# A change to a kernel

A Trainium2 kernel in raw Bass. Each change is traced through the code before it is run; then its result is given, and at the end why.

## The inputs

From the reference program:

~~~python
kernel_name = 'mk_hybrid_d2_jaxref_r8_6f8600'
~~~

The reference program's inputs, by name, type and shape:

~~~text
L0_attn_a_hidden_states: float32 [4, 512, 256]
L0_attn_a_W_qkv: float32 [256, 6144]
L0_attn_a_conv_w: float32 [6144, 1, 4]
L0_attn_a_W_z: float32 [256, 2048]
L0_attn_a_W_b: float32 [256, 16]
L0_attn_a_W_a: float32 [256, 16]
L0_attn_a_dt_bias: float32 [16]
L0_attn_a_A_log: float32 [16]
L0_attn_a_norm_weight: float32 [128]
L0_attn_a_W_out: float32 [2048, 256]
L0_attn_b_A_log: float32 [256, 16]
L0_attn_b_D: float32 [256]
L0_attn_b_W_x: float32 [96, 256]
L0_attn_b_W_dt: float32 [256, 64]
L0_attn_b_b_dt: float32 [256]
L0_ffn_router_w: float32 [256, 8]
L0_ffn_gate_w: float32 [8, 256, 256]
L0_ffn_up_w: float32 [8, 256, 256]
L0_ffn_down_w: float32 [8, 256, 256]
L0_ffn_shared_gate_w: float32 [256, 256]
L0_ffn_shared_up_w: float32 [256, 256]
L0_ffn_shared_down_w: float32 [256, 256]
L1_attn_a_global_tokens: float32 [1, 16, 256]
L1_attn_a_ln_scale: float32 [256]
L1_attn_a_ln_bias: float32 [256]
L1_attn_a_Wq: float32 [256, 256]
L1_attn_a_Wk: float32 [256, 256]
L1_attn_a_Wv: float32 [256, 256]
L1_attn_a_Wo: float32 [256, 256]
L1_attn_b_wq: float32 [256, 256]
L1_attn_b_wk: float32 [256, 256]
L1_attn_b_wv: float32 [256, 256]
L1_attn_b_wo: float32 [256, 256]
L1_attn_b_bo: float32 [256]
L1_ffn_gate_w: float32 [256, 32]
L1_ffn_w_gate: float32 [32, 256, 96]
L1_ffn_w_up: float32 [32, 256, 96]
L1_ffn_w_down: float32 [32, 96, 256]
~~~

## The kernel

This version passes the check below. Parts that the changes do not touch are left out, as marked.

~~~python
from collections import namedtuple
from contextlib import ExitStack, contextmanager
import concourse.bass as bass
from concourse import mybir
from concourse.alu_op_type import AluOpType as ALU
ACT = mybir.ActivationFunctionType
F32 = mybir.dt.float32
F32R = mybir.dt.float32r
BF16 = mybir.dt.bfloat16
U8 = mybir.dt.uint8
U32 = mybir.dt.uint32
AX_X = mybir.AxisListType.X
# ... lines 13 to 16 left out
P = 128
BATCH, SEQ, D = 4, 512, 256
TOKENS = BATCH * SEQ
TILES = TOKENS // P
BT = SEQ // P
KD = D // P
BANK = 512
NEG = -1.0e30
@contextmanager
def signals(nc, names):
    with ExitStack() as st:
        sems = {n: st.enter_context(nc.semaphore(n)) for n in names.split()}
        yield named(**sems)
        for s in sems.values():
            nc.sync.sem_clear(s)
        nc.all_engine_barrier()
# ... lines 33 to 39 left out
    def settle(self, n=None):
        if self.n:
            self.eng.wait_ge(self.sem, self.n if n is None else n)
def make_constants(nc, mem, sb):
    c = Constants()
    c.ident = sb("ident", [P, P], F32)
# ... lines 46 to 78 left out
def layer_norm(nc, sb_in, c, psum, src, normed, normed_t, scale_bias=None, parts=None, aside=None):
# ... lines 80 to 85 left out
        more, also = aside or ("", None)
        s = st.enter_context(signals(nc, "dve_step var_ready std_ready scales_ready even_ready odd_ready turned copied high_ready " + more))
        block = st.enter_context(nc.Block())
# ... lines 89 to 170 left out
def load_input(nc, c, x, zeros, src, slots):
    QB, G = 80, 16
# ... lines 173 to 175 left out
    with signals(nc, "loaded cleared zeroed pool_step") as s, nc.Block() as block:
# ... lines 177 to 180 left out
        def _(pool):
# ... lines 182 to 196 left out
            for j in range(7):
# ... lines 198 to 200 left out
                step(nc.gpsimd.affine_select(out=own, in_=own, compare_op=ALU.is_ge, fill=NEG, base=-G,
                                             pattern=[[-1, n]], channel_multiplier=1))
                step.settle()
                step(nc.gpsimd.affine_select(out=own, in_=own, compare_op=ALU.is_ge, fill=NEG, base=G + 31,
                                             pattern=[[1, n]], channel_multiplier=-1))
                step.settle()
                if j == 0:
                    step(nc.gpsimd.affine_select(out=own, in_=own, compare_op=ALU.is_ge, fill=NEG, base=-G - 31,
                                                 pattern=[[0, n]], channel_multiplier=1))
                    step.settle()
                step(nc.gpsimd.affine_select(out=own, in_=own, compare_op=ALU.is_ge, fill=NEG, base=P - 2,
                                             pattern=[[0, n]], channel_multiplier=-1))
                step.settle()
            step(nc.gpsimd.affine_select(out=mask_t[:, :], in_=mask_t[:, :], compare_op=ALU.is_ge, fill=0.0, base=-G,
                                         pattern=[[0, SEQ]], channel_multiplier=1))
# ... lines 216 to 240 left out
def experts_top1(nc, c, psum, x, normed, w, moved, turn):
    E, NB = 8, TOKENS // BANK
    SLOTS = TILES + E - 1
    EARLY = 3
    ALL = KD * 512 + 2 * D
    BY_POOL = 4
    I32 = mybir.dt.int32
    with ExitStack() as st:
        def sb(name, shape, dt):
            return st.enter_context(nc.sbuf_tensor(f"{name}{nc.next_id()}", shape, dt))
        tokens = [sb("tokens" + a, [P, KD, TOKENS], F32R) for a in "hl"]
        raw = sb("raw", [P, 2, ALL], F32)
        parts = [sb("experts" + a, [P, E + 1, ALL], F32R) for a in "hl"]
        router = sb("router", [P, KD, E], F32)
        router_p = sb("router_p", [P, KD, 2, E], F32R)
# ... lines 256 to 261 left out
        chosen_b = sb("chosen_b", [P, TILES, E], BF16)
# ... lines 263 to 274 left out
        product = sb("product", [P, BANK], F32)
# ... lines 276 to 283 left out
        def part(a, i):
# ... lines 285 to 306 left out
        layer_norm(nc, sb, c, psum, x, normed, None, parts=tokens,
                   aside=("router_in even_in odd_in pool_step", first_experts))
        with signals(nc, "even_in odd_in high_ready pool_low dve_low dve_step logits_ready max_ready exp_ready "
# ... lines 310 to 365 left out
            def _(pe):
# ... lines 367 to 375 left out
                def up(u):
# ... lines 377 to 379 left out
                    cols = slice(n * BANK, (n + 1) * BANK)
# ... lines 381 to 388 left out
                def down(n):
# ... lines 390 to 399 left out
                    mm.then_inc(s.down_ready, 1)
# ... lines 401 to 408 left out
                def counts():
                    pe.wait_ge(s.chosen_ready, 1)
# ... lines 411 to 420 left out
                    mm.then_inc(s.count_ready, 1)
                shared(0, EARLY, counts)
                pe.wait_ge(s.added, EARLY)
# ... lines 424 to 437 left out
                def chosen(a, j, lo, hi):
                    return parts[a][:, bass.ds(names_now[j], 1), lo:hi].rearrange("p a n -> p (a n)")
                def gate_up(j):
                    pe.wait_ge(s.x_ready, j + 1)
                    if j >= 2:
                        pe.wait_ge(s.product_ready, j - 1)
# ... lines 444 to 449 left out
                def turn_hidden(j):
                    pe.wait_ge(s.product_ready, j + 1)
# ... lines 452 to 482 left out
            def _(act):
                def high(i):
                    if i >= 2:
                        act.wait_ge(s.odd_in if i % 2 else s.even_in, 16 * (i // 2))
                    nc.scalar.activation(part(0, i), raw[:, i % 2, :], ACT.Copy).then_inc(s.high_ready, 1)
                def gated(u):
                    act.wait_ge(s.up_ready, u + 1)
                    if u >= 2:
                        act.wait_ge(s.hidden_ready, u - 1)
# ... lines 492 to 494 left out
                act.wait_ge(s.max_ready, 1)
                nc.scalar.activation(score[:, :], score[:, :], ACT.Exp, scale=-1.0).then_inc(s.exp_ready, 1)
# ... lines 497 to 514 left out
                for j in range(SLOTS + 2):
                    if j + 1 < SLOTS:
                        x_high(j + 1)
                    if j < SLOTS:
                        act.wait_ge(s.gate_up_ready, j + 1)
                        if j >= 2:
                            act.wait_ge(s.product_ready, j - 1)
                        nc.scalar.activation(silu[:, j % 2, 0:D], psum[:, j % 2, 0:D], ACT.Silu)\
                            .then_inc(s.silu_ready, 1)
# ... lines 524 to 539 left out
            def _(dve):
                step = Chain(dve, s.dve_step)
                dve.wait_ge(s.logits_ready, 1)
# ... lines 543 to 550 left out
                nc.vector.tensor_copy(score[:, :], top[:, :, 0]).then_inc(s.max_ready, 1)
# ... lines 552 to 556 left out
                nc.vector.tensor_tensor(chosen_b[:, :, :], names[:, None, :].to_broadcast([P, TILES, E]),
                                        index_f[:, :, None].to_broadcast([P, TILES, E]), ALU.is_equal)\
                    .then_inc(s.chosen_ready, 1)
                dve.wait_ge(s.exp_ready, 1)
# ... lines 561 to 567 left out
                dve.wait_ge(s.count_ready, 1)
                dve.wait_ge(s.chosen_ready, 1)
# ... lines 570 to 599 left out
                def hidden(u):
                    n, f = divmod(u, 2)
                    dve.wait_ge(s.gated, u + 1)
                    if n >= 1:
                        dve.wait_ge(s.down_ready, n)
                    if u >= 1:
                        dve.wait_ge(s.hidden_ready, u)
                    step(nc.vector.tensor_tensor(product[:, :], silu[:, u % 2, :], psum[:, 2 + u % 2, :], ALU.mult))
                    step.settle()
                    step(nc.vector.tensor_copy(work[0][:, f, :], product[:, :]))
                    step.settle()
                    nc.vector.tensor_tensor(work[1][:, f, :], product[:, :], work[0][:, f, :], ALU.subtract)\
                        .then_inc(s.hidden_ready, 1)
                def add(n):
                    dve.wait_ge(s.down_ready, n + 1)
                    for k in range(2):
                        xm = x[:, 4 * n + 2 * k:4 * n + 2 * k + 2, :].rearrange("p m d -> p (m d)")
                        ins = nc.vector.tensor_tensor(xm, psum[:, 4 + 2 * (n % 2) + k, :], xm, ALU.add)
                    ins.then_inc(s.added, 1)
                def low(i):
                    dve.wait_ge(s.high_ready, i)
                    nc.vector.tensor_tensor(part(1, i), raw[:, i % 2, :], part(0, i), ALU.subtract)\
                        .then_inc(s.dve_low, 1)
                for u in range(2 * EARLY):
# ... lines 624 to 626 left out
                    if u >= 2 and BY_POOL + u - 1 <= E:
                        low(BY_POOL + u - 1)
                add(EARLY - 1)
                for i in range(BY_POOL + 2 * EARLY - 1, E + 1):
                    low(i)
                def x_low(j):
                    dve.wait_ge(s.x_high, j + 1)
                    nc.vector.tensor_tensor(x_parts[1][:, j % 2, :], psum[:, 2 + j % 2, 0:D], x_parts[0][:, j % 2, :],
                                            ALU.subtract).then_inc(s.x_ready, 1)
                x_low(0)
                for j in range(SLOTS + 1):
                    if j + 1 < SLOTS:
                        x_low(j + 1)
                    if j < SLOTS:
                        dve.wait_ge(s.silu_ready, j + 1)
                        if j >= 2:
                            dve.wait_ge(s.h_turned, j - 1)
                        nc.vector.tensor_tensor(product[:, (j % 2) * D:(j % 2 + 1) * D], silu[:, j % 2, 0:D],
                                                psum[:, j % 2, D:2 * D], ALU.mult).then_inc(s.product_ready, 1)
                    if j >= 1:
                        k = j - 1
                        dve.wait_ge(s.h_high, k + 1)
                        nc.vector.tensor_tensor(h_parts[1][:, k % 2, :], psum[:, 4 + k % 2, 0:D],
                                                h_parts[0][:, k % 2, :], ALU.subtract).then_inc(s.h_ready, 1)
# ... lines 651 to 655 left out
                for g in range(4):
                    dve.wait_ge(back[g], 64 * (turn + 1))
                    if g >= EARLY:
                        dve.wait_ge(s.added, g + 1)
# ... lines 660 to 663 left out
def experts_top8(nc, c, psum, x, normed, w):
    E, I, NB = 32, 96, TOKENS // BANK
    TOP_K = 8
    CAPACITY = 2 * (TOKENS * TOP_K // E)
    GROUPS, PER = 4, 6
    GC = PER * P
    UNITS = GROUPS * NB * PER
    with ExitStack() as st:
        def sb(name, shape, dt):
            return st.enter_context(nc.sbuf_tensor(f"{name}{nc.next_id()}", shape, dt))
        router = sb("router", [P, KD, E], F32)
        router_p = sb("router_p", [P, KD, 2, E], F32R)
        negmax = sb("negmax", [P, TILES], F32)
        prob = sb("prob", [P, TILES, E], F32)
        logits = sb("logits", [P, TILES, E], F32)
        top = sb("top", [P, TILES, 8], F32)
        total = sb("total", [P, TILES], F32)
        rest = logits
# ... lines 682 to 688 stand in the diff
                                for name in ("gate", "up", "down"))
# ... lines 690 to 697 stand in the diff
                src = (w.gate, w.up)[k].rearrange("(q p) c -> p q c", p=P)[:, :, g * GC:(g + 1) * GC]
                to = raw[:, i % 2, :].rearrange("p (q c) -> p q c", q=KD)
            else:
                src = w.down.rearrange("(t p) c -> p t c", p=P)[:, g * PER:(g + 1) * PER, :]
                to = raw[:, i % 2, :].rearrange("p (t c) -> p t c", c=D)
            sp.dma_start(to, src).then_inc(sem, 16)
        def part_of(i):
            g, k = divmod(i, 3)
            return [t[:, g % 2, :] for t in (gate_p, up_p, down_p)[k]]
        def first_pieces(s, block):
            @block.sync
            def _(sp):
# ... lines 710 to 774 stand in the diff
                for m in range(TILES):
                    at = m % 8 * 2 * E
                    for t, n in ((0, 2 * E), (1, E)):
                        for q in range(KD):
                            mm = nc.tensor.matmul(psum[:, 4 + m // 8, at:at + n], tokens[t][:, q, m * P:(m + 1) * P],
                                                  router_p[:, q, 0:n // E, :].rearrange("p a e -> p (a e)"),
                                                  start=(t == 0 and q == 0), stop=(t == 1 and q == KD - 1),
                                                  skip_group_check=True)
# ... lines 783 to 790 stand in the diff
                    for part, bank in ((gate_p, u % 2), (up_p, 2 + u % 2)):
                        for i, (a, r) in enumerate(PARTS):
                            for q in range(KD):
                                mm = nc.tensor.matmul(psum[:, bank, :],
                                                      part[a][:, g % 2, q * GC + t * P:q * GC + (t + 1) * P],
# ... lines 796 to 811 stand in the diff
                    for k in range(4):
                        for i, (a, r) in enumerate(PARTS):
                            mm = nc.tensor.matmul(psum[:, 6 + k // 2, (k % 2) * D:(k % 2 + 1) * D],
                                                  hidden[a][:, u % 2, k * P:(k + 1) * P],
                                                  down_p[r][:, g % 2, t * D:(t + 1) * D],
                                                  start=(t == 0 and i == 0 and k % 2 == 0),
                                                  stop=(t == PER - 1 and i == 2), skip_group_check=True)
                    mm.then_inc(s.down_ready, 1)
                up(0)
                up(1)
                pe.wait_ge(s.chosen_ready, 1)
                nc.tensor.matmul(psum[:, 5, :], c.before_b[:, :], chosen_b[:, :, :].rearrange("p m e -> p (m e)"),
                                 start=True, stop=False, skip_group_check=True)
                for m in range(TILES - 1):
                    n = TILES - 1 - m
                    mm = nc.tensor.matmul(psum[:, 5, (m + 1) * E:].rearrange("p (n e) -> p n e", e=E),
# ... lines 828 to 845 stand in the diff
                act.wait_ge(s.max_ready, 1)
                nc.scalar.activation(prob[:, :, :], logits[:, :, :], ACT.Exp).then_inc(s.exp_ready, 1)
                def gate(u):
                    act.wait_ge(s.up_ready, u + 1)
                    if u >= 2:
                        act.wait_ge(s.product_ready, u - 1)
# ... lines 852 to 861 stand in the diff
            def _(dve):
                step = Chain(dve, s.dve_step)
                dve.wait_ge(s.logits_ready, 1)
                sides = psum[:, 4:6, :].rearrange("p b (m a e) -> p (b m) a e", a=2, e=E)
                step(nc.vector.tensor_copy(logits[:, :, :], sides[:, :, 1, :]))
                step.settle()
                step(nc.vector.tensor_tensor(logits[:, :, :], sides[:, :, 0, :], logits[:, :, :], ALU.add))
                step.settle()
                step(nc.vector.tensor_reduce(negmax[:, :], logits[:, :, :], AX_X, ALU.max))
                step.settle()
                nc.vector.tensor_tensor(logits[:, :, :], logits[:, :, :], negmax[:, :, None].to_broadcast([P, TILES, E]),
                                        ALU.subtract).then_inc(s.max_ready, 1)
                dve.wait_ge(s.exp_ready, 1)
                for m in range(TILES):
                    step(nc.vector.max(top[:, m, :], prob[:, m, :]))
                step.settle()
                step(nc.vector.tensor_reduce(total[:, :], top[:, :, :], AX_X, ALU.add))
                for m in range(TILES):
# ... lines 880 to 904 stand in the diff
                    if v >= NB:
                        dve.wait_ge(s.added, v - NB + 1)
                    for k in range(2):
                        xm = x[:, 4 * n + 2 * k:4 * n + 2 * k + 2, :].rearrange("p m d -> p (m d)")
                        ins = nc.vector.tensor_tensor(xm, psum[:, 6 + k, :], xm, ALU.add)
# ... lines 910 to 923 stand in the diff
                    nc.vector.tensor_tensor(hidden[1][:, u % 2, :], now, hidden[0][:, u % 2, :], ALU.subtract)\
                        .then_inc(s.hidden_ready, 1)
                    if u % PER == 0 and u > 0:
                        add(u // PER - 1)
                add(GROUPS * NB - 1)
def selective_scan(nc, c, psum, x, normed, w):
    N, R = 16, 64
    WIDE = KD * BANK
    UNITS = BATCH * N
    BY_POOL = 4
    with ExitStack() as st:
        def sb(name, shape, dt=F32):
            return st.enter_context(nc.sbuf_tensor(f"{name}{nc.next_id()}", shape, dt))
        normed_t = sb("normed_t", [P, KD, TOKENS])
        wx = sb("wx", [P, KD, P])
        wdt = sb("wdt", [R, D])
        a_log = sb("a_log", [P, KD, N])
        a_neg = sb("a_neg", [P, KD, N])
        d_col = sb("d_col", [P, KD])
        b_dt = sb("b_dt", [P, KD])
        pick = sb("pick", [P, 2 * N, P], F32R)
        both = sb("both", [P, 2, BANK], F32R)
# ... lines 946 to 957 left out
        def weights(s, block):
            @block.sync
            def _(sp):
                by_dim = w.x_t.rearrange("(k p) r -> p k r", p=P)
                sp.dma_start(wx[:, :, 0:R + 2 * N], by_dim).then_inc(s.loaded, 16)
                sp.dma_start(wx[:, :, R + 2 * N:P], by_dim[:, :, R:R + 2 * N]).then_inc(s.loaded, 16)
# ... lines 964 to 970 left out
            def _(pool):
                step = Chain(pool, s.pool_step)
                ones = drive[:, :, :].rearrange("p a i -> p (a i)")[:, 0:N * P].rearrange("p (n i) -> p n i", i=P)
                step(nc.gpsimd.memset(both[0:R, :, :].bitcast(F32), 0.0))
                step(nc.gpsimd.memset(decay[:, :, BANK:BANK + 1], 0.0))
                for part in range(2):
                    step(nc.gpsimd.memset(ones, 0.0))
                    for first in (R, R + 2 * N):
                        step.settle()
                        step(nc.gpsimd.affine_select(out=ones, in_=ones, compare_op=ALU.not_equal, fill=1.0,
                                                     base=-first - N * part, pattern=[[-1, N], [0, P]],
                                                     channel_multiplier=1))
                    step.settle()
                    step(nc.gpsimd.tensor_copy(pick[:, N * part:N * (part + 1), :], ones))
                    step.settle()
        layer_norm(nc, sb, c, psum, x, normed, normed_t, aside=("loaded pool_step", weights))
# ... lines 987 to 996 left out
        with signals(nc, "neg_ready xp_psum dt_ready high_ready both_ready pre_psum sides_ready exp_done log_done sum_ready "
# ... lines 998 to 1005 left out
            def _(pe):
                def project(b):
                    if b > 1:
                        pe.wait_ge(s.added, 2 * (b - 1))
# ... lines 1010 to 1021 left out
                def spread_b(g):
                    if g >= 1:
                        pe.wait_ge(s.b_out, g)
                    if g % N == 0:
                        pe.wait_ge(s.both_ready, g // N + 1)
# ... lines 1027 to 1033 left out
                def turn(b):
                    pe.wait_ge(s.y_ready, KD * (b + 1))
                    if b > 0:
                        pe.wait_ge(s.added, 2 * b)
# ... lines 1038 to 1072 left out
            def _(act):
                nc.scalar.activation(a_neg[:, :, :], a_log[:, :, :], ACT.Exp).then_inc(s.neg_ready, 1)
                act.wait_ge(s.neg_ready, 1)
                nc.scalar.activation(a_neg[:, :, :], a_neg[:, :, :], ACT.Copy, scale=-1.0).then_inc(s.neg_ready, 1)
                def split(b):
# ... lines 1078 to 1082 left out
                    nc.scalar.activation(dt_in[:, :], psum[0:R, y_bank(b, 0), :], ACT.Copy).then_inc(s.dt_ready, 1)
                def sides(b):
# ... lines 1085 to 1087 left out
                    for k in range(KD):
                        now = slice(k * BANK, (k + 1) * BANK)
                        nc.scalar.activation(mag[:, now], psum[:, y_bank(b, k), :], ACT.Abs, bias=b_dt[:, k:k + 1])
                        ins = nc.scalar.activation(above[:, now], psum[:, y_bank(b, k), :], ACT.Relu,
                                                   bias=b_dt[:, k:k + 1])
                    ins.then_inc(s.sides_ready, 1)
# ... lines 1094 to 1097 left out
                def b_out(g):
# ... lines 1099 to 1101 left out
                    nc.scalar.activation(b_row[:, g % 4, :], psum[:, 0, :], ACT.Copy).then_inc(s.b_out, 1)
                def c_out(g):
# ... lines 1104 to 1106 left out
                    nc.scalar.activation(c_row[:, :], psum[:, 1 + g % 2, :], ACT.Copy).then_inc(s.c_out, 1)
# ... lines 1108 to 1137 left out
            def _(pool):
                def steps_out(b):
                    pool.wait_ge(s.log_done, b + 1)
                    if b > 1:
                        pool.wait_ge(s.decay_ready, N * (b - 1))
                    nc.gpsimd.tensor_tensor(delta[:, b % 2, :], above[:, :], mag[:, :], ALU.add).then_inc(s.sum_ready, 1)
                    pool.wait_ge(s.sum_ready, b + 1)
                    if b > 1:
                        pool.wait_ge(s.drive_ready, N * (b - 1))
# ... lines 1147 to 1178 left out
            def _(dve):
                def rest(b):
                    dve.wait_ge(s.high_ready, b + 1)
                    nc.vector.tensor_tensor(both[R + 2 * N:P, b % 2, :], psum[R + 2 * N:P, y_bank(b, 0), :],
                                            both[R + 2 * N:P, b % 2, :], ALU.subtract).then_inc(s.both_ready, 1)
# ... lines 1184 to 1198 left out
                def y_out(b):
                    dve.wait_ge(s.summed, N * (b + 1))
# ... lines 1201 to 1226 left out
def attention(nc, c, psum, x, normed_t, w, windowed):
    H, DH, G, WINDOW = 16, 16, 16, 32
    HG = 4
    NG = H // HG
    side = WINDOW + G
    with ExitStack() as st:
        def sb(name, shape, dt):
            return st.enter_context(nc.sbuf_tensor(f"{name}{nc.next_id()}", shape, dt))
# ... lines 1235 to 1246 left out
        prob = sb("prob", [P, 2, HG, BANK], F32)
# ... lines 1248 to 1299 left out
        with nc.Fori(0, BATCH) as b:
            with signals(nc, "x_ready side_ready proj_psum proj_ready scored topped dve_step exped scaled "
# ... lines 1302 to 1319 left out
                def job_psum(n):
                    to, rows, cols, _, _ = jobs[n]
# ... lines 1322 to 1502 left out
    UNITS = BATCH * H
# ... lines 1504 to 1508 left out
        def sb(name, shape, dt=F32):
            return st.enter_context(nc.sbuf_tensor(f"{name}{nc.next_id()}", shape, dt))
# ... lines 1511 to 1549 left out
        layer_norm(nc, sb, c, psum, x, normed, None, parts=tokens,
                   aside=("q_in k_in v_in o_in bo_in pool_step", weights))
# ... lines 1552 to 1608 left out
                def spread(b, g):
                    if b > 0:
                        sp.wait_ge(s.turned_last, H * (b - 1) + 4 * g + 4)
                    sp.wait_ge(q_out[g // 2], 32 * (b + 1))
                    sp.wait_ge(k_out[g // 2], 32 * (b + 1))
                    for a in range(2):
                        for to, src in ((qs[:, a, :, :], w.stack_q), (ks[:, :, :], w.stack_k)):
                            rows = src[g // 2, :, :, :]
                            rows = bass.AP(tensor=rows.tensor, offset=rows.offset + (64 * a + 2 * (g % 2)) * BANK,
                                           ap=[[4 * BANK, DH], [P * BANK, 4], [1, 2 * BANK]])
                            sp.dma_start(to[64 * a:64 * a + 64, 2 * g:2 * g + 2, :].rearrange("p j n -> p (j n)")
                                         .bitcast(F32), rows).then_inc(group_in[g], 16)
# ... lines 1621 to 1924 left out
        def sb(name, shape):
            return st.enter_context(nc.sbuf_tensor(f"{name}{nc.next_id()}", shape, F32))
# ... lines 1927 to 1935 left out
        more, also = aside
        s = st.enter_context(signals(nc, "dve_step var_ready std_ready var2_ready std2_ready scales_ready even_ready odd_ready shift_ready "
                                         "turned full_ready high_ready low_ready scale_in " + more))
        block = st.enter_context(nc.Block())
# ... lines 1940 to 2015 left out
def attention_window(nc, c, psum, x, normed, w):
    H, DH, G, PAIRS = 16, 16, 16, 8
    QB, NB = 80, 7
# ... lines 2019 to 2023 left out
    UNITS = BATCH * H
# ... lines 2025 to 2029 left out
        def sb(name, shape, dt=F32):
            return st.enter_context(nc.sbuf_tensor(f"{name}{nc.next_id()}", shape, dt))
# ... lines 2032 to 2165 left out
                def spread(b, g):
                    if b > 0:
                        sp.wait_ge(s.turned_s, H * (b - 1) + 4 * g + 4)
                    sp.wait_ge(q_out[g // 2], 32 * (b + 1))
                    sp.wait_ge(k_out[g // 2], 48 * (b + 1))
                    for a in range(2):
                        for to, src, row in ((qs[:, a, 2 * g:2 * g + 2, :].rearrange("p j n -> p (j n)"), w.stack_q, QW),
                                             (ks[:, 2 * g:2 * g + 2, :, :].rearrange("p j b n -> p (j b n)"), w.stack_k,
                                              NB * P)):
                            rows = src[g // 2]
                            rows = bass.AP(tensor=rows.tensor, offset=rows.offset + (64 * a + 2 * (g % 2)) * row,
                                           ap=[[4 * row, DH], [P * row, 4], [1, 2 * row]])
                            sp.dma_start(to[64 * a:64 * a + 64, :].bitcast(F32), rows).then_inc(group_in[g], 16)
# ... lines 2179 to 2463 left out
def gated_delta(nc, c, psum, x, normed, w):
    H, DK, TAPS = 16, 128, 4
    LEVELS = (4, 5, 6)
    SMALL = 16
# ... lines 2468 to 2473 left out
    with ExitStack() as st:
        def sb(name, shape, dt):
            return st.enter_context(nc.sbuf_tensor(name, shape, dt))
# ... lines 2477 to 2686 left out
        UNITS = 3 * BATCH
# ... lines 2688 to 2730 left out
        with signals(nc, NAMES) as s, nc.Block() as block:
# ... lines 2732 to 3085 left out
            def _(act):
# ... lines 3087 to 3113 left out
                for h in HEADS:
# ... lines 3115 to 3128 left out
                    for g in CH:
                        for b in range(BATCH):
                            m = b * BT + g
                            ins = nc.scalar.activation(decay[:, g, b, :], log_rows[:, b, g * P:(g + 1) * P],
# ... lines 3133 to 3138 left out
                    nc.scalar.activation(packed(corners, 2), quarter(lower, 2), ACT.Copy).then_inc(s.corners_ready, 1)
                    for g in CH:
                        act.wait_ge(s.k_turned, NCHUNK * h + g + 1)
                        for b in range(BATCH):
                            ins = nc.scalar.activation(k_end[:, g, b, :], psum[:, 2 * g, b * P:(b + 1) * P], ACT.Copy,
                                                       scale=column(to_end[:, :], g)[:, b:b + 1])
                        ins.then_inc(s.k_ready, 1)
# ... lines 3146 to 3150 left out
                    nc.scalar.activation(quarter(inv_t, 2), packed(swapped, 2), ACT.Copy).then_inc(s.side_block, 1)
                    if h + 1 < H:
                        last_tap(h + 1, 0)
                    for n in range(len(LEVELS)):
                        rows = rows_of(n)
                        for j in range(2):
# ... lines 3157 to 3161 left out
                            nc.scalar.activation(halves[0:rows, 2 * j:2 * j + 2, :, :]
                                                 .rearrange("p g b i -> p (g b i)"), psum[0:rows, 2 * j, :], ACT.Copy).then_inc(s.half_ready, 1)
# ... lines 3164 to 3190 left out
            def _(dve):
                step = Chain(dve, s.dve_step)
                def other_taps(h, u):
                    dve.wait_ge(s.tap_done, UNITS * h + u + 1)
                    for back in range(1, TAPS):
                        ins = nc.vector.scalar_tensor_tensor(
# ... lines 3197 to 3202 left out
                    ins.then_inc(s.conv_done, 1)
# ... lines 3204 to 3216 left out
                def add_out(h, i):
                    ch, j = divmod(i, 2)
                    dve.wait_ge(s.out_psum, FILLS * h + i + 1)
                    for e in range(2):
                        b = 2 * j + e
                        xm = x[:, b * BT + ch, :]
                        ins = nc.vector.scalar_tensor_tensor(
                            out=xm, in0=psum[:, fill_bank(h, i), e * D:(e + 1) * D],
                            scalar=factor[:, ch, b:b + 1], in1=xm, op0=ALU.mult, op1=ALU.add)
                    ins.then_inc(s.added, 1)
                for u in range(UNITS):
                    other_taps(0, u)
                for h in HEADS:
# ... lines 3230 to 3295 left out
                    for j in range(1, SMALL - 1):
                        n = SMALL - 1 - j
                        part = partial[:, 0:j * n].rearrange("p (c i) -> p c i", c=j)
# ... lines 3299 to 3305 left out
                    spread = corners.rearrange("p (i k c) -> p i k c", i=SMALL, k=2)
# ... lines 3307 to 3371 left out
                    for ch in CH:
# ... lines 3373 to 3378 left out
                        for b in range(BATCH):
                            m = b * BT + ch
                            ins = nc.vector.scalar_tensor_tensor(out=right[:, b, :], in0=psum[:, 0, b * P:(b + 1) * P],
                                                                 scalar=old_gate[:, m:m + 1], in1=v_norm[:, ch, b, :],
                                                                 op0=ALU.mult, op1=ALU.add)
                        ins.then_inc(s.right_ready, 1)
# ... lines 3385 to 3404 left out
def program(nc, w, out, stages="gemfawcw"):
    with ExitStack() as st:
        def sb(name, shape, dt):
            return st.enter_context(nc.sbuf_tensor(name, shape, dt))
        psum = st.enter_context(nc.psum_tensor("psum", [P, 8, BANK], F32))
# ... lines 3410 to 3416 left out
        load_input(nc, c, x, normed, w["L0_attn_a_hidden_states"], w["L0_ffn_slots_in"])
        def group(prefix, **names):
            return named(**{k: w[prefix + v] for k, v in names.items()})
        delta_w = group("L0_attn_a_", w_qkv="W_qkv", conv_w="conv_w", w_z="W_z", w_b="W_b", w_a="W_a",
                        dt_bias="dt_bias", a_log="A_log", norm="norm_weight", w_out="W_out", rows="rows")
        scan_w = group("L0_attn_b_", a_log="A_log", d="D", x_t="W_x_t", dt_t="W_dt_t", b_dt="b_dt")
        top1_w = group("L0_ffn_", router="router_w", experts="experts", shared="shared", slots_in="slots_in",
                       slots_out="slots_out")
# ... lines 3425 to 3431 stand in the diff
                continue
            if stage in "ef":
                experts_top1(nc, c, psum, x, normed, top1_w, moved, routed)
                routed += 1
                continue
            if stage == "m":
                selective_scan(nc, c, psum, x, normed, scan_w)
                continue
# ... lines 3440 to 3452 left out
def kernel(**inputs):
# ... lines 3454 to 3457 left out
    arrays, tensors = {}, {}
    pairs = [inputs["L0_ffn_" + n] for n in ("gate_w", "up_w", "down_w")]
    alone = [inputs["L0_ffn_shared_" + n] for n in ("gate_w", "up_w", "down_w")]
    def packed(gate, up, down):
        sides = np.concatenate([np.asarray(gate), np.asarray(up)], axis=-1)
        e = sides.shape[0]
        sides = sides.reshape(e, KD, P, 2 * D).transpose(0, 2, 1, 3).reshape(e, P, -1)
        low = np.asarray(down).reshape(e, 2, P, D).transpose(0, 2, 1, 3).reshape(e, P, -1)
        return np.concatenate([sides, low], axis=-1)
# ... lines 3467 to 3469 left out
    for name, a in inputs.items():
# ... lines 3471 to 3480 left out
            a = a.reshape(-1, D)
        a = np.ascontiguousarray(a)
        arrays[name] = a
        tensors[name] = nc.dram_tensor(name, a.shape, mybir.dt.from_np(a.dtype), kind="ExternalInput").ap()
    for name in ("L0_ffn_slots_in", "L0_ffn_slots_out"):
        tensors[name] = nc.dram_tensor(name, ((TILES + 7) * P, D), F32).ap()
    for name, shape in (("stack_q", (2, 4, P, BANK)), ("stack_k", (2, 4, P, BANK))):
        tensors["L1_attn_b_" + name] = nc.dram_tensor("L1_attn_b_" + name, shape, F32).ap()
# ... lines 3489 to 3494 stand in the diff
    return r.results[0]["out"]
~~~

## The check

Each version is built for the chip and then run in the instruction-level simulator with its race detector on. The run must end, and the outputs must be finite and agree with the reference within bounds. A version can fail by a data race, a semaphore race, a deadlock, NaN or inf, wrong values, a read of memory that it has not written, or a refusal by the build. The simulator fills memory that was never written with NaN and refuses most reads of bytes that still belong to an earlier tile. The race detector takes semaphore waits and drains, with what follows from them, as order. Queue order serves between TensorE's matmuls and transposes, except in the row-tile case below; on another engine it does not order a compute instruction's write after an earlier compute instruction's read, whatever the distance. It also counts as data races, when nothing orders them, two engines on one PSUM bank and 32-partition quadrant, reads included; two matmuls from different row tiles of one tiling mode into one bank and quadrant; and two Pool instructions in which different Q7 cores both read or both write the same 16 partitions, the cores being counted from each operand's start partition. A wait on an engine's compute instruction covers its earlier compute instructions. Most reads of SBUF or PSUM bytes last written under another tensor's name are refused, padding included.

## Change 1, to the kernel above

~~~diff
--- before.py
+++ after.py
@@ -682,7 +682,6 @@
         chosen = sb("chosen", [P, TILES, E], F32)
         chosen_b = sb("chosen_b", [P, TILES, E], BF16)
         weight = sb("weight", [P, TILES, E], F32)
-        weight_two = sb("weight_two", [P, TILES, 2, E], F32)
         raw = sb("raw", [P, 2, KD * GC], F32)
         tokens = [sb("tokens" + a, [P, KD, TOKENS], F32R) for a in "hl"]
         gate_p, up_p, down_p = ([sb(name + a, [P, 2, KD * GC], F32R) for a in "hl"]
@@ -690,8 +689,9 @@
         hidden = [sb("hidden" + a, [P, 2, BANK], F32R) for a in "hl"]
         product = sb("product", [P, 2, BANK], F32)
         silu = sb("silu", [P, 2, BANK], F32)
-        row_of = sb("row_of", [P, E * I], F32R)
-        weight_t = sb("weight_t", [P, TOKENS], F32R)
+        weight_t = sb("weight_t", [E, TOKENS], F32)
+        RING = 4
+        rows = sb("rows", [P, RING, BANK], F32)
         def load_piece(sp, i, sem):
             g, k = divmod(i, 3)
             if k < 2:
@@ -710,65 +710,66 @@
                 sp.dma_start(router[:, :, :], w.router.rearrange("(k p) e -> p k e", p=P)).then_inc(s.router_in, 16)
                 load_piece(sp, 0, s.even_in)
                 load_piece(sp, 1, s.odd_in)
-                sp.wait_ge(s.rows_step, 16)
-                sp.dma_start(row_of[E:2 * E, :].bitcast(F32), row_of[0:E, :].bitcast(F32)).then_inc(s.rows_copied, 16)
-                sp.wait_ge(s.rows_copied, 16)
+                sp.wait_ge(s.even_in, 16)
+                sp.wait_ge(s.odd_in, 16)
             @block.gpsimd
             def _(pool):
                 pool.wait_ge(s.router_in, 16)
                 step = Chain(pool, s.rows_step)
-                step(nc.gpsimd.memset(row_of[:, :].bitcast(F32), 0.0))
-                step(nc.gpsimd.memset(weight_t[:, :].bitcast(F32), 0.0))
                 step(nc.gpsimd.tensor_copy(router_p[:, :, 0, :], router[:, :, :]))
-                rows = product[0:E, :, :].rearrange("p a n -> p (a n)")
-                N = 2 * BANK
-                for r in range(3):
-                    step(nc.gpsimd.memset(rows, 1.0))
-                    step.settle()
-                    step(nc.gpsimd.affine_select(out=rows, in_=rows, compare_op=ALU.is_ge, fill=0.0, base=r * N,
-                                                 pattern=[[1, N]], channel_multiplier=-I))
-                    step.settle()
-                    step(nc.gpsimd.affine_select(out=rows, in_=rows, compare_op=ALU.is_ge, fill=0.0,
-                                                 base=I - 1 - r * N, pattern=[[-1, N]], channel_multiplier=I))
-                    step.settle()
-                    ins = nc.gpsimd.tensor_copy(row_of[0:E, r * N:(r + 1) * N], rows)
-                    if r == 0:
-                        step(nc.gpsimd.tensor_tensor(router_p[:, :, 1, :], router[:, :, :], router_p[:, :, 0, :],
-                                                     ALU.subtract))
-                    step(ins)
-                    step.settle()
-                for i in range(2):
-                    high, low = part_of(i)
-                    pool.wait_ge((s.even_in, s.odd_in)[i], 16)
-                    nc.gpsimd.tensor_copy(high, raw[:, i, :]).then_inc(s.piece_high, 1)
-                    pool.wait_ge(s.piece_high, i + 1)
-                    nc.gpsimd.tensor_tensor(low, raw[:, i, :], high, ALU.subtract)
+                step.settle()
+                step(nc.gpsimd.tensor_tensor(router_p[:, :, 1, :], router[:, :, :], router_p[:, :, 0, :], ALU.subtract))
+                step.settle()
         layer_norm(nc, sb, c, psum, x, normed, None, parts=tokens,
-                   aside=("router_in even_in odd_in piece_high rows_step rows_copied", first_pieces))
+                   aside=("router_in even_in odd_in rows_step", first_pieces))
         def unit(u):
             v, t = divmod(u, PER)
             g, n = divmod(v, NB)
             return v, g, n, t
-        with signals(nc, "even_in odd_in piece_high piece_ready dve_step logits_ready max_ready exp_ready "
-                         "chosen_ready count_ready weight_ready weight_turned weight_high weight_split up_ready "
-                         "silu_ready spread product_ready hidden_ready down_ready added") as s, nc.Block() as block:
+        with signals(nc, "even_in odd_in rows_out rows_in piece_high piece_ready dve_step logits_ready max_ready exp_ready "
+                         "picked chosen_ready count_ready weight_ready weight_turned weight_copied up_ready "
+                         "silu_ready product_ready hidden_ready down_ready added") as s, nc.Block() as block:
             @block.sync
             def _(sp):
-                for i in range(2, 3 * GROUPS):
-                    if i >= 4:
-                        sp.wait_ge(s.piece_ready, i - 3)
+                def piece(i):
+                    sp.wait_ge(s.piece_ready, i - 1)
                     load_piece(sp, i, (s.even_in, s.odd_in)[i % 2])
+                def weight_rows(u):
+                    v, g, n, t = unit(u)
+                    first, inside = divmod((g * PER + t) * P, I)
+                    part = min(I - inside, P)
+                    if u >= RING:
+                        sp.wait_ge(s.product_ready, u - RING + 1)
+                    cols = slice(n * BANK, (n + 1) * BANK)
+                    sp.dma_start(rows[0:part, u % RING, :], w.rows[first, cols].partition_broadcast(part))\
+                        .then_inc(s.rows_in, 16)
+                    sp.dma_start(rows[part:P, u % RING, :], w.rows[first + 1, cols].partition_broadcast(P - part))\
+                        .then_inc(s.rows_in, 16)
+                for i in range(2, 6):
+                    piece(i)
+                sp.wait_ge(s.weight_copied, 4)
+                sp.dma_start(w.rows, weight_t[:, :]).then_inc(s.rows_out, 16)
+                sp.wait_ge(s.rows_out, 16)
+                for u in range(UNITS):
+                    weight_rows(u)
+                    v, g, n, t = unit(u)
+                    if g + 2 < GROUPS and n == 1 and t == 0:
+                        piece(3 * (g + 2))
+                        piece(3 * (g + 2) + 1)
+                    if 0 < g < GROUPS - 1 and n == 0 and t == PER - 1:
+                        piece(3 * (g + 1) + 2)
                 sp.wait_ge(s.even_in, 16 * (3 * GROUPS // 2 - 1))
                 sp.wait_ge(s.odd_in, 16 * (3 * GROUPS // 2 - 1))
             @block.gpsimd
             def _(pool):
-                for i in range(2, 3 * GROUPS):
+                for i in range(3 * GROUPS):
                     high, low = part_of(i)
-                    pool.wait_ge((s.even_in, s.odd_in)[i % 2], 16 * (i // 2))
+                    if i >= 2:
+                        pool.wait_ge((s.even_in, s.odd_in)[i % 2], 16 * (i // 2))
                     if i // 3 >= 2:
                         pool.wait_ge(s.down_ready, NB * PER * (i // 3 - 1))
                     nc.gpsimd.tensor_copy(high, raw[:, i % 2, :]).then_inc(s.piece_high, 1)
-                    pool.wait_ge(s.piece_high, i - 1)
+                    pool.wait_ge(s.piece_high, i + 1)
                     nc.gpsimd.tensor_tensor(low, raw[:, i % 2, :], high, ALU.subtract).then_inc(s.piece_ready, 1)
             @block.tensor
             def _(pe):
@@ -783,8 +784,8 @@
                 mm.then_inc(s.logits_ready, 1)
                 def up(u):
                     v, g, n, t = unit(u)
-                    if t == 0 and n == 0 and g > 0:
-                        pe.wait_ge(s.piece_ready, 3 * g)
+                    if t == 0 and n == 0:
+                        pe.wait_ge(s.piece_ready, 3 * g + 2)
                     if u >= 2:
                         pe.wait_ge(s.product_ready, u - 1)
                     cols = slice(n * BANK, (n + 1) * BANK)
@@ -796,16 +797,10 @@
                                                       tokens[r][:, q, cols], start=(i == 0 and q == 0),
                                                       stop=(i == 2 and q == KD - 1))
                     mm.then_inc(s.up_ready, 1)
-                def spread(u):
-                    v, g, n, t = unit(u)
-                    if u == 0:
-                        pe.wait_ge(s.weight_split, 4)
-                    nc.tensor.matmul(psum[:, 4 + u % 2, :], row_of[:, (g * PER + t) * P:(g * PER + t + 1) * P],
-                                     weight_t[:, n * BANK:(n + 1) * BANK], start=True, stop=True).then_inc(s.spread, 1)
                 def down(u):
                     v, g, n, t = unit(u)
                     if t == 0 and n == 0:
-                        pe.wait_ge(s.piece_ready, 3 * g + 1)
+                        pe.wait_ge(s.piece_ready, 3 * g + 3)
                     pe.wait_ge(s.hidden_ready, u + 1)
                     if t == 0 and v >= 1:
                         pe.wait_ge(s.added, v)
@@ -828,18 +823,15 @@
                                           c.ones_b[:, :], chosen_b[:, m:m + 1, :].to_broadcast([P, n, E]),
                                           start=False, stop=(m == TILES - 2), skip_group_check=True)
                 mm.then_inc(s.count_ready, 1)
-                pe.wait_ge(s.weight_ready, 2)
+                pe.wait_ge(s.weight_ready, 1)
                 for j in range(4):
                     for t in range(4):
-                        both = weight_two[:, 4 * j + t, :, :].rearrange("p a e -> p (a e)")
-                        mm = nc.tensor.transpose(psum[0:2 * E, 4 + j, t * P:(t + 1) * P], both, c.ident[:, :])
+                        mm = nc.tensor.transpose(psum[0:E, 4 + j, t * P:(t + 1) * P], weight[:, 4 * j + t, :],
+                                                 c.ident[:, :])
                     mm.then_inc(s.weight_turned, 1)
-                spread(0)
-                spread(1)
                 for u in range(1, UNITS + 1):
                     if 2 <= u < UNITS:
                         up(u)
-                        spread(u)
                     down(u - 1)
             @block.scalar
             def _(act):
@@ -852,10 +844,12 @@
                     nc.scalar.activation(silu[:, u % 2, :], psum[:, u % 2, :], ACT.Silu).then_inc(s.silu_ready, 1)
                 gate(0)
                 gate(1)
+                act.wait_ge(s.picked, 1)
+                nc.scalar.activation(chosen_b[:, :, :], chosen[:, :, :], ACT.Copy).then_inc(s.chosen_ready, 1)
                 for j in range(4):
                     act.wait_ge(s.weight_turned, j + 1)
-                    nc.scalar.activation(weight_t[0:2 * E, j * BANK:(j + 1) * BANK], psum[0:2 * E, 4 + j, :], ACT.Copy)\
-                        .then_inc(s.weight_high, 1)
+                    nc.scalar.activation(weight_t[:, j * BANK:(j + 1) * BANK], psum[0:E, 4 + j, :], ACT.Copy)\
+                        .then_inc(s.weight_copied, 1)
                 for u in range(2, UNITS):
                     gate(u)
             @block.vector
@@ -880,25 +874,17 @@
                     step(nc.vector.match_replace(rest[:, m, :], top[:, m, :], prob[:, m, :], -1.0))
                 step.settle()
                 step(nc.vector.reciprocal(total[:, :], total[:, :]))
-                step(nc.vector.tensor_scalar(chosen[:, :, :], rest[:, :, :], 0.0, None, ALU.is_lt))
-                step.settle()
-                nc.vector.tensor_copy(chosen_b[:, :, :], chosen[:, :, :]).then_inc(s.chosen_ready, 1)
-                step(nc.vector.tensor_tensor(weight[:, :, :], prob[:, :, :], chosen[:, :, :], ALU.mult))
+                nc.vector.tensor_scalar(chosen[:, :, :], rest[:, :, :], 0.0, None, ALU.is_lt).then_inc(s.picked, 1)
+                step(nc.vector.scalar_tensor_tensor(out=weight[:, :, :], in0=rest[:, :, :], scalar=0.0, in1=prob[:, :, :],
+                                                    op0=ALU.is_lt, op1=ALU.mult))
                 step.settle()
                 step(nc.vector.tensor_tensor(weight[:, :, :], weight[:, :, :],
                                              total[:, :, None].to_broadcast([P, TILES, E]), ALU.mult))
                 step.settle()
                 dve.wait_ge(s.count_ready, 1)
-                for a in range(2):
-                    nc.vector.scalar_tensor_tensor(
-                        out=weight_two[:, :, a, :], in0=psum[:, 5, :].rearrange("p (m e) -> p m e", e=E),
-                        scalar=float(CAPACITY), in1=weight[:, :, :], op0=ALU.is_lt, op1=ALU.mult)\
-                        .then_inc(s.weight_ready, 1)
-                for j in range(4):
-                    low = weight_t[E:2 * E, j * BANK:(j + 1) * BANK]
-                    dve.wait_ge(s.weight_high, j + 1)
-                    nc.vector.tensor_tensor(low, psum[E:2 * E, 4 + j, :], low, ALU.subtract)\
-                        .then_inc(s.weight_split, 1)
+                nc.vector.scalar_tensor_tensor(
+                    out=weight[:, :, :], in0=psum[:, 5, :].rearrange("p (m e) -> p m e", e=E),
+                    scalar=float(CAPACITY), in1=weight[:, :, :], op0=ALU.is_lt, op1=ALU.mult).then_inc(s.weight_ready, 1)
                 def add(v):
                     n = v % NB
                     dve.wait_ge(s.down_ready, PER * (v + 1))
@@ -910,14 +896,14 @@
                     ins.then_inc(s.added, 1)
                 for u in range(UNITS):
                     dve.wait_ge(s.silu_ready, u + 1)
-                    dve.wait_ge(s.spread, u + 1)
                     if u >= 2:
                         dve.wait_ge(s.hidden_ready, u - 1)
                         dve.wait_ge(s.down_ready, u - 1)
                     now = product[:, u % 2, :]
                     step(nc.vector.tensor_tensor(now, silu[:, u % 2, :], psum[:, 2 + u % 2, :], ALU.mult))
                     step.settle()
-                    nc.vector.tensor_tensor(now, now, psum[:, 4 + u % 2, :], ALU.mult).then_inc(s.product_ready, 1)
+                    dve.wait_ge(s.rows_in, 32 * (u + 1))
+                    nc.vector.tensor_tensor(now, now, rows[:, u % RING, :], ALU.mult).then_inc(s.product_ready, 1)
                     dve.wait_ge(s.product_ready, u + 1)
                     step(nc.vector.tensor_copy(hidden[0][:, u % 2, :], now))
                     step.settle()
@@ -3425,7 +3411,7 @@
         window_w = group("L1_attn_a_", stack_q="stack_q", stack_k="stack_k", global_t="global_tokens_t", ln_scale="ln_scale", ln_bias="ln_bias",
                          q_t="Wq_t", k_t="Wk_t", v_t="Wv_t", o_t="Wo_t")
         causal_w = group("L1_attn_b_", stack_q="stack_q", stack_k="stack_k", q_t="wq_t", k_t="wk_t", v_t="wv_t", o_t="wo_t", bo="bo")
-        top8_w = group("L1_ffn_", router="gate_w", gate="w_gate", up="w_up", down="w_down")
+        top8_w = group("L1_ffn_", router="gate_w", gate="w_gate", up="w_up", down="w_down", rows="rows")
         for stage in stages:
             if stage == "w":
                 experts_top8(nc, c, psum, x, normed, top8_w)
@@ -3489,6 +3475,7 @@
     for name, shape in (("stack_q", (2, 4, P, 560)), ("stack_k", (2, 4, P, 7, P))):
         tensors["L1_attn_a_" + name] = nc.dram_tensor("L1_attn_a_" + name, shape, F32).ap()
     tensors["L0_attn_a_rows"] = nc.dram_tensor("L0_attn_a_rows", (2, 16, TOKENS), F32).ap()
+    tensors["L1_ffn_rows"] = nc.dram_tensor("L1_ffn_rows", (32, TOKENS), F32).ap()
     out = nc.dram_tensor("out", (BATCH, SEQ, D), F32, kind="ExternalOutput").ap()
     program(nc, tensors, out)
     r = run_bass_kernel_spmd(nc, [arrays], core_ids=[0])
~~~

### Trace

1. The hunks in order.
   - Buffers: `weight_two` and `row_of` are removed. `weight_t` becomes [32, 2048] F32, and `rows` [128, 4, 512] F32 is added.
   - First block: Pool makes only `router_p`, and SP waits for pieces 0 and 1 of `raw`.
   - Second block, SP: new `piece(i)`, `weight_rows(u)`, a store of `weight_t` to `w.rows`, and the semaphores `rows_out` and `rows_in`.
   - Pool splits all 12 pieces here, and the `piece_high` and `piece_ready` counts shift.
   - PE: waits `3 * g + 2` and `3 * g + 3`; `spread` goes; the transposes write 32 partitions of banks 4 to 7.
   - ACT: makes `chosen_b` after `picked`, and copies to `weight_t` with `weight_copied`.
   - DVE: fused weight arithmetic, and the final multiply reads `rows[:, u % RING, :]` after `rows_in`.
   - Program: a DRAM tensor `L1_ffn_rows` (32, 2048) and its name in `top8_w`.

2. Space. Per partition, `weight_two` gives back 4 KiB and `row_of` 12 KiB; `rows` takes 8 KiB; `weight_t` keeps 8 KiB. The total shrinks.

3. First block. Could pieces 0 and 1 be unlanded when Pool later reads `raw`? SP executes `sp.wait_ge(s.even_in, 16)` and the `odd_in` wait with one DMA on each. Pool settles between the two `router_p` operations. The data are complete before the block ends.

4. Piece counts. `piece(i)` waits `piece_ready` at `i - 1`, which means pieces 0 to i-2 are split and slot i % 2 is free. For i=2 that is 1, for i=5 it is 4, for i=11 it is 10. Pool waits `16 * (i // 2)`: 16 at i=2, 80 at i=10, and five even loads give 80. Only one load per semaphore is outstanding, because the next one of that parity waits for the split of the last. These waits are unambiguous. `piece_high` reaches i+1 in order on Pool.

5. Could SP hang between pieces and rows? NB=4, UNITS=96. Pieces 6 and 7 are loaded at u=6, piece 8 at u=29, pieces 9 and 10 at u=30, and piece 11 at u=53. At u=29 `piece(8)` waits for piece 6, whose split waits `down_ready` 24. Rows 0 to 29 are already issued, so units 0 to 23 can finish. `piece(9)` at u=30 needs 8, which is piece 7, on the same downs. `piece(10)` needs piece 8, just loaded. At u=53 `piece(11)` needs piece 9, and its split needs `down_ready` 48, again below the rows issued. `up(72)` needs 11, pieces 9 and 10; `down(72)` needs 12. Each load is issued before its consumer must have it, so no cycle appears.

6. Startup cycle. PE does `up(0)` and `up(1)` after `piece_ready` 2. ACT does `gate(0)` and `gate(1)`, then `picked`, then `chosen_ready`. PE counts, DVE finishes `weight`, PE transposes, ACT copies. SP waits `weight_copied` 4 after pieces 2 to 5, whose splits need no `down_ready`. DVE's unit 0 then waits for `rows_in`. The chain ends.

7. PSUM. Transposes to banks 4 and 5 follow DVE's reads, because `weight_ready` follows the read of bank 5, and the logits were read before `picked`. ACT's copies from banks 6 and 7 precede `down(0)`: its `hidden_ready` depends on the row loads, which SP issues after `weight_copied` 4. The removed `spread` frees banks 4 and 5, so no wait there is missed.

8. Weight arithmetic. `picked` rides on the write of `chosen`. The next operation reads `rest` and `prob`, with both already settled, and writes only `weight`. The reciprocal is an earlier step, so the settle before its use covers it. The in-place `weight` update has one PSUM input. Every new operand is on an engine that may touch it.

9. Row indices. `divmod(128k, 96)`: k=0 gives expert 0 and part 96; k=1 gives expert 1, inside 32, part 64; k=2 gives expert 2, inside 64, part 32; k=3 gives expert 4, part 96; k=23 gives expert 30, part 32, and `first + 1` is 31. Neither DMA is empty and no index passes 31. DRAM `w.rows` is stored and `rows_out` waited to 16 before a read.

10. Slot reuse. `weight_rows(4)` waits `product_ready` 1, so unit 0's multiply of slot 0 is complete. `weight_rows(95)` waits 92, unit 91, same slot 3. The reuse is ordered.

11. Is `rows_in` exact? Each unit issues two DMAs, each `.then_inc(s.rows_in, 16)`, and DVE waits `32 * (u + 1)`. For u=0..3 `weight_rows` has no wait, so eight DMAs can be in flight on one semaphore, up to 128. DVE's first wait is 32. It is meant for the two DMAs of unit 0. The Trainium skill page on DMA bandwidth and descriptors states that a DMA's engines post their increments independently, that completion is not FIFO per issuing engine, and that two DMAs in flight on one semaphore let a wait pass on the later one's increments. Thus increments of unit 1's DMAs, together with some of unit 0's, can give 32 while part of slot 0 is missing.

12. Does anything else hold them? Between `weight_rows(0)` and `weight_rows(3)` stand only Python conditions: the piece calls begin at u=6. In a middle trip, u=40, SP may issue rows 40 once product 36 is done, so rows 37 to 40 can be outstanding while DVE waits `32 * 38` for unit 37. The ambiguity recurs until the final units; at u=95 the wait 3072 is the full total and therefore exact. Both are on SP's queue, but queue order is not completion order and the check does not take it as an order of these increments. The suspicion holds.

13. Weighing. Buffers, pieces, PSUM and indices come out ordered. The wait on `rows_in` at 32 can be met by different sets of DMA increments, from the first units onward and by construction. The underlying read of `rows` is then also unordered against its load, but the ambiguous wait is the fault itself. The forecast is a failure reported as a semaphore race, with a data race on `rows` as the alternative.

Verdict before the run: it fails with a semaphore race (chance of passing: 7 in 100).

### Result

The version failed with a semaphore race.

~~~text
SemaphoreRace: DVE (I-34106) waits for semaphore $105 rows_in >= 32, which can be met by SP (I-30779) (incremented it to 16), SP (I-30780) (incremented it to 32) and also by SP (I-30784) (incremented it to 96), SP (I-30785) (incremented it to 112): on hardware the wait may pass after either.
~~~

## Trying a fix

Step 11 found it: DVE's wait `rows_in` >= 32 is met by the first two increments, 16 and 32, or by later DMAs' 96 and 112. Each ring slot gets its own semaphore: `product_ready` already holds that slot's next pair of loads behind the wait.

~~~diff
--- before.py
+++ after.py
@@ -727,7 +727,8 @@
             g, n = divmod(v, NB)
             return v, g, n, t
-        with signals(nc, "even_in odd_in rows_out rows_in piece_high piece_ready dve_step logits_ready max_ready exp_ready "
+        with signals(nc, "even_in odd_in rows_out rows_in0 rows_in1 rows_in2 rows_in3 piece_high piece_ready dve_step logits_ready max_ready exp_ready "
                          "picked chosen_ready count_ready weight_ready weight_turned weight_copied up_ready "
                          "silu_ready product_ready hidden_ready down_ready added") as s, nc.Block() as block:
+            rows_in = (s.rows_in0, s.rows_in1, s.rows_in2, s.rows_in3)
             @block.sync
             def _(sp):
@@ -743,7 +744,7 @@
                     cols = slice(n * BANK, (n + 1) * BANK)
                     sp.dma_start(rows[0:part, u % RING, :], w.rows[first, cols].partition_broadcast(part))\
-                        .then_inc(s.rows_in, 16)
+                        .then_inc(rows_in[u % RING], 16)
                     sp.dma_start(rows[part:P, u % RING, :], w.rows[first + 1, cols].partition_broadcast(P - part))\
-                        .then_inc(s.rows_in, 16)
+                        .then_inc(rows_in[u % RING], 16)
                 for i in range(2, 6):
                     piece(i)
@@ -903,5 +904,5 @@
                     step(nc.vector.tensor_tensor(now, silu[:, u % 2, :], psum[:, 2 + u % 2, :], ALU.mult))
                     step.settle()
-                    dve.wait_ge(s.rows_in, 32 * (u + 1))
+                    dve.wait_ge(rows_in[u % RING], 32 * (u // RING + 1))
                     nc.vector.tensor_tensor(now, now, rows[:, u % RING, :], ALU.mult).then_inc(s.product_ready, 1)
                     dve.wait_ge(s.product_ready, u + 1)
~~~

Unit u waits 32 * (u // 4 + 1) on its slot's semaphore, which is all that has been issued there: the next pair waits for `product_ready` u + 1, after that wait. Slot 3 ends at 32 * 24 = 768, with 24 units. Three more semaphores are taken and no space. The waits add no cycle, since the loads keep their order. What remains is a second fault hidden by the first, perhaps in the weight path or the piece loads, though the printed orders hold. Chance of passing: 88 in 100.

The patched version passed the check.

The pass confirms that a semaphore per ring slot removes the ambiguous wait, and that no second fault lay behind it in the simulator; the patched version was not run on a chip. This cures the fault. Up to four units' loads can still be in flight, and no part of the change is given up: the cost is three more semaphores. The three edits were tested together only.

## Why change 1 failed

The Trainium skill page on DMA bandwidth and descriptors gives the rule: completion is not FIFO per issuing engine, so each in-flight slot needs its own semaphore. Before the change the factor came from PE's `spread` through PSUM, under a semaphore that only PE's matmuls raised, so no DMA count was involved.

A chip could read stale rows too: the skill reports stale partitions observed on trn2 from two in-flight DMAs sharing a semaphore. This kernel on a chip is not run.

The trace in hindsight. Steps 11 and 12 decided it, and they hold: several units are in flight on one semaphore, and the wait asks for less than the increments already issued. The message confirms this for the first wait.

The patched version, which alters only the row semaphores, settles the doubts about deadlock and PSUM in the simulator.

To carry over. When a change adds a ring of DMA loads, check whether loads for several slots can be in flight on one semaphore while a consumer waits for a partial count. A load that the wait does not count must be ordered after the wait, or after the increments that the wait counts. One semaphore per slot gives this, when the slot's next load is held until its consumer is done and the wait asks for all that was issued on that semaphore.
